# A change to a kernel

A Trainium2 kernel in Tile for eight cores. Each change is traced through the code before it is run; then its result is given, and at the end why.

## The inputs

From the reference program:

~~~python
kernel_name = 'mk_adj_seq_d2_adj_r2_edc3fb'
~~~

The reference program's inputs, by name, type and shape, before any split over the cores:

~~~text
x: bfloat16 [64, 128, 256]
adj: bfloat16 [64, 128, 128]
L0_gnn_Wq: bfloat16 [256, 256]
L0_gnn_bq: bfloat16 [256]
L0_gnn_Wk: bfloat16 [256, 256]
L0_gnn_bk: bfloat16 [256]
L0_gnn_Wv: bfloat16 [256, 256]
L0_gnn_bv: bfloat16 [256]
L0_gnn_Wo: bfloat16 [256, 256]
L0_gnn_bo: bfloat16 [256]
L0_gnn_g1: bfloat16 [256]
L0_gnn_b1: bfloat16 [256]
L0_gnn_g2: bfloat16 [256]
L0_gnn_b2: bfloat16 [256]
L0_gnn_Wf1: bfloat16 [256, 1024]
L0_gnn_bf1: bfloat16 [1024]
L0_gnn_Wf2: bfloat16 [1024, 256]
L0_gnn_bf2: bfloat16 [256]
L1_gnn_W1: bfloat16 [256, 256]
L1_gnn_a_src1: bfloat16 [8, 32]
L1_gnn_a_dst1: bfloat16 [8, 32]
L1_gnn_g1: bfloat16 [256]
L1_gnn_b1: bfloat16 [256]
L1_gnn_W2: bfloat16 [256, 256]
L1_gnn_a_src2: bfloat16 [1, 256]
L1_gnn_a_dst2: bfloat16 [1, 256]
L1_gnn_g2: bfloat16 [256]
L1_gnn_b2: bfloat16 [256]
~~~

## The kernel

This version passes the check below.

~~~python
import math
import concourse.bass as bass
import concourse.tile as tile
from concourse import mybir
from concourse.libnrt import PhysicalAddress
from concourse.masks import make_identity
from concourse.replica_groups import get_dma_mask_from_physical, logical_to_physical_core_id
from concourse.kernels.custom_comms.operand import get_peer_info
BF = mybir.dt.bfloat16
F32 = mybir.dt.float32
AF = mybir.ActivationFunctionType
OP = mybir.AluOpType
AX = mybir.AxisListType
ET = mybir.EngineType
EIGHT = ("core_a", "core_b", "hbm")
G = 8
NP = 4
D = 256
H = 8
HD = 32
INV = 1.0 / math.sqrt(HD)
C0 = 0.0
C1 = 0.0
def input_shard_spec():
    return {"x": (EIGHT, None, None), "adj": (EIGHT, None, None)}
def kernel(tc, ins, outs):
    nc = tc.nc
    x, adj, out = ins["x"], ins["adj"], outs[0]
    from contextlib import ExitStack
    with ExitStack() as ctx:
        ctx.enter_context(nc.allow_low_precision(reason="bf16 activations"))
        ctx.enter_context(nc.allow_non_contiguous_dma(reason="small"))
        cst = ctx.enter_context(tc.tile_pool(name="cst", bufs=1))
        wk = ctx.enter_context(tc.tile_pool(name="wk", bufs=2))
        w4 = ctx.enter_context(tc.tile_pool(name="w4", bufs=4))
        sm = ctx.enter_context(tc.tile_pool(name="sm", bufs=8))
        ps = ctx.enter_context(tc.tile_pool(name="ps", bufs=8, space=bass.MemoryType.PSUM))
        dr = ctx.enter_context(tc.tile_pool(name="dr", bufs=4, space=bass.MemoryType.DRAM))
        def mm():
            return ps.tile([128, 512], F32, name="mm")
        def mmb():
            return ps.tile([128, 1024], BF, name="mm")
        cur = {"load": None, "insts": []}
        NS = mybir.DependencyInfo(mybir.DependencyClass.NoSync, mybir.DependencyReason.DATA)
        def phase(table, after=()):
            ld = nc.scalar.preload_act_table_set(table)
            for i in cur["insts"] + list(after):
                tc.add_manual_dep(ld.ins, i.ins.name, NS, reason="table phase")
            cur["load"], cur["insts"] = ld, []
        def act(**kw):
            i = nc.scalar.activation(**kw)
            if kw["func"] in (AF.Exp, AF.Ln, AF.Gelu):
                tc.add_manual_dep(i.ins, cur["load"].ins.name, NS, reason="table phase")
                cur["insts"].append(i)
            return i
        EXPS, GELU = "natural_log_exp_and_others", "gelu_and_others"
        phase(EXPS)
        res = cst.tile([128, 2, NP * 512], BF, name="res")
        xs = cst.tile([128, G, D], BF, name="xs")
        adjs = cst.tile([128, G, 128], BF, name="adjs")
        xr = x.rearrange("g p d -> p g d")
        nc.sync.dma_start(out=xs[:, 0:4], in_=xr[:, 0:4])
        row = {}
        prms = []
        vecs = [["L0_gnn_g1", "L0_gnn_b1", "L0_gnn_bq", "L0_gnn_bk", "L0_gnn_bv"],
                ["L0_gnn_g2", "L0_gnn_b2", "L0_gnn_bf1", "L1_gnn_g1", "L1_gnn_b1", "L1_gnn_g2", "L1_gnn_b2"]]
        for i, ns in enumerate(vecs):
            t = cst.tile([32, 128], BF, name=f"prm{i}")
            nc.vector.memset(t[:], 0.0)
            prms.append(t)
            r = 0
            for n in ns:
                row[n] = 32 * i + r
                r += 8 if n == "L0_gnn_bf1" else 2
        row["bf1"] = row["L0_gnn_bf1"]
        def vload(names):
            for n in names:
                i, r = divmod(row[n], 32)
                k = 8 if n == "L0_gnn_bf1" else 2
                nc.sync.dma_start(out=prms[i][r:r + k, :], in_=ins[n].rearrange("(c p) -> c p", p=128))
        def wload(n, cols, kt=2):
            t = cst.tile([128, kt, cols], BF, name="w_" + n)
            nc.sync.dma_start(out=t[:], in_=ins[n].rearrange("(k p) n -> p k n", p=128))
            return t
        vload(["L0_gnn_g1", "L0_gnn_b1"])
        wq = wload("L0_gnn_Wq", D)
        vload(["L0_gnn_bq", "L0_gnn_bk", "L0_gnn_bv"])
        wk_ = wload("L0_gnn_Wk", D)
        nc.sync.dma_start(out=xs[:, 4:8], in_=xr[:, 4:8])
        wv = wload("L0_gnn_Wv", D)
        nc.sync.dma_start(out=adjs[:], in_=adj.rearrange("g p m -> p g m"))
        wo = wload("L0_gnn_Wo", D)
        rows = cst.tile([1, 6, 256], BF, name="rows")
        nc.sync.dma_start(out=rows[:, 0, :], in_=ins["L0_gnn_bo"][:].unsqueeze(0))
        nc.sync.dma_start(out=rows[:, 1, :], in_=ins["L0_gnn_bf2"][:].unsqueeze(0))
        vload(vecs[1])
        wf1 = wload("L0_gnn_Wf1", 1024)
        wf2 = wload("L0_gnn_Wf2", D, kt=8)
        w1x = cst.tile([128, 2, 264], BF, name="w1x")
        nc.sync.dma_start(out=w1x[:, :, 0:256], in_=ins["L1_gnn_W1"].rearrange("(k p) n -> p k n", p=128))
        w2x = cst.tile([128, 2, 257], BF, name="w2x")
        nc.sync.dma_start(out=w2x[:, :, 0:256], in_=ins["L1_gnn_W2"].rearrange("(k p) n -> p k n", p=128))
        nc.sync.dma_start(out=rows[:, 2, :], in_=ins["L1_gnn_a_src1"].rearrange("h k -> (h k)").unsqueeze(0))
        nc.sync.dma_start(out=rows[:, 3, :], in_=ins["L1_gnn_a_dst1"].rearrange("h k -> (h k)").unsqueeze(0))
        nc.sync.dma_start(out=rows[:, 4, :], in_=ins["L1_gnn_a_src2"][:])
        nc.sync.dma_start(out=rows[:, 5, :], in_=ins["L1_gnn_a_dst2"][:])
        ident = cst.tile([128, 128], BF, name="ident")
        make_identity(nc, ident[:])
        ones = cst.tile([128, 128], BF, name="ones")
        nc.gpsimd.memset(ones[:], 1.0)
        eps0 = cst.tile([128, 1], F32, name="eps0")
        nc.gpsimd.memset(eps0[:], 1e-5)
        eps1 = cst.tile([128, 1], F32, name="eps1")
        nc.gpsimd.memset(eps1[:], 1e-6)
        cm0 = cst.tile([128, 1], F32, name="cm0")
        nc.gpsimd.memset(cm0[:], C0 - 1.0)
        cm1 = cst.tile([128, 1], F32, name="cm1")
        nc.gpsimd.memset(cm1[:], C1)
        pc = cst.tile([128, 64], F32, name="pc")
        def col(n, c):
            return pc[:, row[n] + c:row[n] + c + 1]
        def ln_stats(src, n, eps, act=act):
            st = sm.tile([128, n, 6], F32, name="lnst")
            mv = sm.tile([128, n, 2], F32, name="lnmv")
            for i, a in enumerate(src):
                nc.vector.bn_stats(out=st[:, i, :], in_=a)
            for i in range(n):
                nc.vector.bn_aggr(out=mv[:, i, :], in_=st[:, i, :])
            rs = sm.tile([128, n], F32, name="lnrs")
            act(out=rs[:], in_=mv[:, :, 1], func=AF.Ln, bias=eps[:], scale=1.0)
            act(out=rs[:], in_=rs[:], func=AF.Exp, scale=-0.5)
            nm = sm.tile([128, n], F32, name="lnnm")
            nc.vector.scalar_tensor_tensor(out=nm[:], in0=mv[:, :, 0], scalar=-1.0, in1=rs[:], op0=OP.mult, op1=OP.mult)
            return rs, nm
        def ln_steps(src, n, eps):
            st = sm.tile([128, n, 6], F32, name="lnst")
            mv = sm.tile([128, n, 2], F32, name="lnmv")
            for i, a in enumerate(src):
                nc.vector.bn_stats(out=st[:, i, :], in_=a)
            for i in range(n):
                nc.vector.bn_aggr(out=mv[:, i, :], in_=st[:, i, :])
            yield 0.42 * n + 0.15
            rs = sm.tile([128, n], F32, name="lnrs")
            act(out=rs[:], in_=mv[:, :, 1], func=AF.Ln, bias=eps[:], scale=1.0)
            act(out=rs[:], in_=rs[:], func=AF.Exp, scale=-0.5)
            nm = sm.tile([128, n], F32, name="lnnm")
            nc.vector.scalar_tensor_tensor(out=nm[:], in0=mv[:, :, 0], scalar=-1.0, in1=rs[:], op0=OP.mult, op1=OP.mult)
            yield 0.9
            return rs, nm
        def normalize(eng, dst, src, rs, nm, i):
            eng.tensor_scalar(out=dst, in0=src, scalar1=rs[:, i:i + 1], scalar2=nm[:, i:i + 1], op0=OP.mult, op1=OP.add)
        def transpose_affine(dst, xn, n, gname, bname, engs):
            pt = mmb()
            v = pt[:].rearrange("p (c t) -> p c t", c=2)
            for c in range(2):
                for i in range(n):
                    nc.tensor.transpose(v[:, c, i * 128:(i + 1) * 128], xn[:, i, c * 128:(c + 1) * 128], ident[:])
            for c in range(2):
                affine(engs[c], dst[:, c, :], v[:, c, 0:n * 128], col(gname, c), col(bname, c))
        def affine(e, dst, src, sc, bi):
            if e == "a":
                act(out=dst, in_=src, func=AF.Identity, bias=bi, scale=sc if sc is not None else 1.0)
            elif sc is None:
                nc.vector.tensor_scalar(out=dst, in0=src, scalar1=bi, scalar2=None, op0=OP.add)
            else:
                nc.vector.tensor_scalar(out=dst, in0=src, scalar1=sc, scalar2=bi, op0=OP.mult, op1=OP.add)
        def pcols(i):
            ptp = mmb()
            nc.tensor.transpose(ptp[:, 0:32], prms[i][:], ident[0:32, 0:32])
            nc.vector.tensor_copy(out=pc[:, 32 * i:32 * i + 32], in_=ptp[:, 0:32])
        pcols(0)
        qT = cst.tile([128, 2, 1024], BF, name="qT")
        kT = cst.tile([128, 2, 1024], BF, name="kT")
        V = cst.tile([128, G, H, 33], BF, name="V")
        nc.gpsimd.memset(V[:, :, :, 32:33], 1.0)
        m0 = cst.tile([128, G, 128], BF, name="m0")
        m1 = cst.tile([128, G, 128], BF, name="m1")
        bor = cst.tile([128, 256], BF, name="bor")
        bfr = cst.tile([128, 256], BF, name="bfr")
        def l0_proj(q):
            gs = range(4 * q, 4 * q + 4)
            rs, nm = yield from ln_steps([xs[:, g, :] for g in gs], 4, eps0)
            xn = wk.tile([128, 4, D], BF, name="xn")
            for i, g in enumerate(gs):
                normalize(nc.vector, xn[:, i, :], xs[:, g, :], rs, nm, i)
            yield 1.1
            nT = wk.tile([128, 2, 512], BF, name="nT")
            transpose_affine(nT, xn, 4, "L0_gnn_g1", "L0_gnn_b1", "vv")
            yield 1.6
            sl = slice(512 * q, 512 * q + 512)
            for w, dst, b, es in ((wq, qT, "L0_gnn_bq", "aa"), (wk_, kT, "L0_gnn_bk", "vv")):
                for c in range(2):
                    p = mm()
                    for k in range(2):
                        nc.tensor.matmul(p[:], lhsT=w[:, k, c * 128:(c + 1) * 128], rhs=nT[:, k, :], start=k == 0, stop=k == 1)
                    affine(es[c], dst[:, c, sl], p[:], None, col(b, c))
                    yield 0.5
            for i in range(0, 4, 2):
                p = mm()
                for j in range(2):
                    for k in range(2):
                        nc.tensor.matmul(p[:, j * 256:(j + 1) * 256], lhsT=nT[:, k, (i + j) * 128:(i + j + 1) * 128], rhs=wv[:, k, :], start=k == 0, stop=k == 1)
                g = 4 * q + i
                act(out=V[:, g:g + 2, :, 0:32], in_=p[:].rearrange("p (g h d) -> p g h d", g=2, h=H), func=AF.Copy)
                yield 0.5
        def masks():
            pt = mmb()
            for g in range(G):
                nc.tensor.transpose(pt[:, g * 128:(g + 1) * 128], adjs[:, g, :], ident[:])
            aT = pt[:].rearrange("p (g n) -> p g n", g=G)
            ew = w4.tile([128, 2, G, 128], BF, name="R")
            e0, w0 = ew[:, 0], ew[:, 1]
            act(out=e0, in_=aT, func=AF.Exp, bias=cm0[:], scale=2.0)
            nc.vector.tensor_scalar(out=w0, in0=aT, scalar1=0.75, scalar2=0.25, op0=OP.mult, op1=OP.add)
            nc.vector.tensor_tensor(out=m0[:], in0=e0, in1=w0, op=OP.mult)
            act(out=m1[:], in_=aT, func=AF.Exp, bias=cm1[:], scale=1.0)
        def rowbias():
            bvB = cst.tile([128, 2, 128], BF, name="bvB")
            for c in range(2):
                nc.vector.tensor_copy(out=bvB[:, c, :], in_=col("L0_gnn_bv", c).to_broadcast([128, 128]))
            p = mm()
            nc.tensor.matmul(p[:, 0:256], lhsT=ones[0:1, :], rhs=rows[:, 0, :], start=True, stop=False)
            for k in range(2):
                nc.tensor.matmul(p[:, 0:256], lhsT=bvB[:, k, :], rhs=wo[:, k, :], start=False, stop=k == 1)
            act(out=bor[:], in_=p[:, 0:256], func=AF.Copy)
            p2 = mm()
            nc.tensor.matmul(p2[:, 0:256], lhsT=ones[0:1, :], rhs=rows[:, 1, :], start=True, stop=True)
            act(out=bfr[:], in_=p2[:, 0:256], func=AF.Copy)
        def resid(q):
            for p in (2 * q, 2 * q + 1):
                nc.gpsimd.tensor_tensor(out=xb[:, 2 * p:2 * p + 2], in0=xs[:, 2 * p:2 * p + 2], in1=bor[:].unsqueeze(1).to_broadcast([128, 2, D]), op=OP.add)
        rD = cst.tile([128, G, H], F32, name="rD")
        xb = xs
        hid = cst.tile([128, G, D], BF, name="hid")
        hb = hid
        attn = cst.tile([128, G, D], BF, name="attn")
        attT = cst.tile([128, 2, 1024], BF, name="attT")
        Es = {}
        def l0_sc(p):
            g0 = 2 * p
            E = w4.tile([128, 2, 2, 2, 2, 128], BF, name="R")
            for half in range(2):
                sc = [mm(), mm()]
                for c in range(2):
                    for j in range(2):
                        for r_ in range(2):
                            rg = 2 * half + r_
                            rp = slice(32 * rg, 32 * rg + 32)
                            t = slice((g0 + j) * 128, (g0 + j + 1) * 128)
                            o = (c * 2 + j) * 128
                            nc.tensor.matmul(sc[r_][:, o:o + 128], lhsT=kT[rp, c, t], rhs=qT[rp, c, t], start=True, stop=True)
                for r_ in range(2):
                    act(out=E[:, half, r_].rearrange("p c g n -> p (c g n)"), in_=sc[r_][:], func=AF.Exp, scale=INV)
                yield 1.2
            Es[p] = E
        def l0_attn(p):
            g0 = 2 * p
            E = Es.pop(p)
            for half in range(2):
                Ev = E[:, half].rearrange("p r c g n -> p (r c) (g n)")
                nc.vector.tensor_tensor(out=Ev, in0=Ev, in1=m0[:, g0:g0 + 2, :].rearrange("p g n -> p (g n)").unsqueeze(1).to_broadcast([128, 4, 256]), op=OP.mult)
            yield 1.4
            for j in range(2):
                g = g0 + j
                o = mm()
                ov = o[:, 0:264].rearrange("p (h d) -> p h d", h=H)
                for h in range(H):
                    nc.tensor.matmul(ov[:, h, :], lhsT=E[:, (h % 4) // 2, h % 2, h // 4, j, :], rhs=V[:, g, h, :], start=True, stop=True)
                rd = rD[:, g, :]
                nc.vector.reciprocal(out=rd, in_=ov[:, :, 32])
                nc.vector.tensor_tensor(out=attn[:, g, :].rearrange("p (h d) -> p h d", h=H), in0=ov[:, :, 0:32], in1=rd.unsqueeze(2).to_broadcast([128, H, HD]), op=OP.mult)
            yield 1.3
            pt = mmb()
            v = pt[:].rearrange("p (c t) -> p c t", c=2)
            for c in range(2):
                for j in range(2):
                    nc.tensor.transpose(v[:, c, j * 128:(j + 1) * 128], attn[:, g0 + j, c * 128:(c + 1) * 128], ident[:])
            act(out=attT[:, :, g0 * 128:(g0 + 2) * 128], in_=v[:, :, 0:256], func=AF.Copy)
            yield 0.8
            o = mm()
            for j in range(2):
                for k in range(2):
                    nc.tensor.matmul(o[:, j * 256:(j + 1) * 256], lhsT=attT[:, k, (g0 + j) * 128:(g0 + j + 1) * 128], rhs=wo[:, k, :], start=k == 0, stop=k == 1)
            nc.vector.tensor_tensor(out=hid[:, g0:g0 + 2, :], in0=o[:].rearrange("p (g d) -> p g d", g=2), in1=xb[:, g0:g0 + 2, :], op=OP.add)
            yield 1.6
        h2T = cst.tile([128, 2, 1024], BF, name="h2T")
        def ffn_ln(p):
            g0 = 2 * p
            rs, nm = yield from ln_steps([hid[:, g0 + j, :] for j in range(2)], 2, eps0)
            xn = w4.tile([128, 2, D], BF, name="xn2")
            for j in range(2):
                normalize(nc.vector if p >= 2 else nc.gpsimd, xn[:, j, :], hid[:, g0 + j, :], rs, nm, j)
            yield 1.2
            transpose_affine(h2T[:, :, g0 * 128:(g0 + 2) * 128], xn, 2, "L0_gnn_g2", "L0_gnn_b2", "va")
            nc.gpsimd.tensor_tensor(out=hb[:, g0:g0 + 2, :], in0=hid[:, g0:g0 + 2, :], in1=bfr[:].unsqueeze(1).to_broadcast([128, 2, D]), op=OP.add)
            yield 1.3
        gT = cst.tile([128, 8, 1024], BF, name="gT")
        def ffn_up(q):
            sl = slice(512 * q, 512 * q + 512)
            for c in range(8):
                u = mm()
                for k in range(2):
                    nc.tensor.matmul(u[:], lhsT=wf1[:, k, c * 128:(c + 1) * 128], rhs=h2T[:, k, sl], start=k == 0, stop=k == 1)
                act(out=gT[:, c, sl], in_=u[:], func=AF.Gelu, bias=pc[:, row["bf1"] + c:row["bf1"] + c + 1])
                yield 0.57
        x3 = hid
        def ffn_down(p):
            g0 = 2 * p
            o = mm()
            for j in range(2):
                for c in range(8):
                    nc.tensor.matmul(o[:, j * 256:(j + 1) * 256], lhsT=gT[:, c, (g0 + j) * 128:(g0 + j + 1) * 128], rhs=wf2[:, c, :], start=c == 0, stop=c == 7)
            nc.vector.tensor_tensor(out=x3[:, g0:g0 + 2, :], in0=o[:].rearrange("p (g d) -> p g d", g=2), in1=hb[:, g0:g0 + 2, :], op=OP.add)
            yield 2.6
        ws2 = cst.tile([128, 2, 128], BF, name="ws2")
        wst = cst.tile([128, 2, 48], BF, name="wst")
        nc.gpsimd.memset(wst[:], 0.0)
        blk = cst.tile([48, 8, 128], BF, name="blk")
        sel = cst.tile([48, 8, 128], BF, name="sel")
        for o in (0, 32):
            nc.gpsimd.tensor_copy(out=blk[o:o + 16], in_=ident[o:o + 16, o:o + 8].unsqueeze(2).to_broadcast([16, 8, 128]))
            nc.gpsimd.tensor_copy(out=sel[o:o + 16], in_=ident[o:o + 16, o + 8:o + 16].unsqueeze(2).to_broadcast([16, 8, 128]))
        abs_ = cst.tile([128, 4, 256], BF, name="abs")
        def l1_weights():
            for i in range(2):
                ab = mm()
                nc.tensor.matmul(ab[:], lhsT=ones[0:1, :], rhs=rows[:, 2 + 2 * i:4 + 2 * i, :].rearrange("p a f -> p (a f)"), start=True, stop=True)
                act(out=abs_[:, 2 * i:2 * i + 2].rearrange("p a f -> p (a f)"), in_=ab[:], func=AF.Copy)
            yield 1.5
            tmp = w4.tile([128, 4, 2, 256], BF, name="R")
            red = cst.tile([128, 2, 2, 8], F32, name="wred")
            red2 = cst.tile([128, 2, 2], F32, name="wred2")
            for i in range(4):
                w = w1x if i < 2 else w2x
                nc.gpsimd.tensor_tensor(out=tmp[:, i], in0=w[:, :, 0:256], in1=abs_[:, i, :].unsqueeze(1).to_broadcast([128, 2, 256]), op=OP.mult)
            yield 5.0
            for i in range(2):
                nc.vector.tensor_reduce(out=red[:, i], in_=tmp[:, i].rearrange("p k (h d) -> p k h d", h=H), axis=AX.X, op=OP.add)
                nc.vector.tensor_reduce(out=red2[:, i], in_=tmp[:, 2 + i], axis=AX.X, op=OP.add)
            yield 2.8
            nc.vector.tensor_copy(out=w1x[:, :, 256:264], in_=red[:, 1])
            for o in (0, 32):
                nc.vector.tensor_copy(out=wst[:, :, o:o + 8], in_=red[:, 1])
                nc.vector.tensor_copy(out=wst[:, :, o + 8:o + 16], in_=red[:, 0])
            nc.vector.tensor_copy(out=w2x[:, :, 256:257], in_=red2[:, 1].unsqueeze(2))
            for k in range(2):
                nc.vector.tensor_copy(out=ws2[:, k, :], in_=red2[:, 0, k:k + 1].to_broadcast([128, 128]))
            yield 1.0
        H1 = cst.tile([128, G, H, 33], BF, name="H1")
        H2 = cst.tile([128, G, 257], BF, name="H2")
        x4 = attn
        snd = [cst.tile([128, 512], BF, name=f"snd{p}") for p in range(NP)]
        rts = {}
        def l1_a1(p):
            g0 = 2 * p
            rs, nm = yield from ln_steps([x3[:, g0 + j, :] for j in range(2)], 2, eps1)
            xn = w4.tile([128, 2, D], BF, name="xn3")
            for j in range(2):
                normalize(nc.gpsimd, xn[:, j, :], x3[:, g0 + j, :], rs, nm, j)
            yield 1.2
            nT = w4.tile([128, 2, 256], BF, name="nT3")
            transpose_affine(nT, xn, 2, "L1_gnn_g1", "L1_gnn_b1", "aa")
            yield 1.3
            sr = mm()
            for k in range(2):
                nc.tensor.matmul(sr[0:48, 0:256], lhsT=wst[:, k, :], rhs=nT[:, k, :], start=k == 0, stop=k == 1)
            rt = w4.tile([48, 256], BF, name="rt")
            act(out=rt[:], in_=sr[0:48, 0:256], func=AF.Copy)
            yield 0.6
            for j in range(2):
                hp = mm()
                for k in range(2):
                    nc.tensor.matmul(hp[:, 0:264], lhsT=nT[:, k, j * 128:(j + 1) * 128], rhs=w1x[:, k, :], start=k == 0, stop=k == 1)
                act(out=H1[:, g0 + j, :, 32], in_=hp[:, 256:264], func=AF.Exp)
                nc.vector.tensor_tensor(out=H1[:, g0 + j, :, 0:32], in0=hp[:, 0:256].rearrange("p (h d) -> p h d", h=H),
                                        in1=H1[:, g0 + j, :, 32:33].to_broadcast([128, H, HD]), op=OP.mult)
            yield 1.2
            rts[p] = rt
        def l1_a2(p):
            g0 = 2 * p
            rt = rts[p]
            R = w4.tile([128, 2, 8, 128], BF, name="R")
            kp = [slice(32 * j, 32 * j + 16) for j in range(2)]
            for hh in range(2):
                hs = slice(4 * hh, 4 * hh + 4)
                bs = [mm(), mm()]
                for j in range(2):
                    nc.tensor.matmul(bs[j][:], lhsT=rt[kp[j], j * 128:(j + 1) * 128], rhs=blk[kp[j], hs, :].rearrange("p h n -> p (h n)"), start=True, stop=False)
                for h in range(4):
                    for j in range(2):
                        nc.tensor.matmul(bs[j][:, h * 128:(h + 1) * 128], lhsT=sel[kp[j], 4 * hh + h, :], rhs=rt[kp[j], j * 128:(j + 1) * 128], start=False, stop=h == 3)
                for j in range(2):
                    act(out=R[:, j, hs].rearrange("p h n -> p (h n)"), in_=bs[j][:], func=AF.Exp, scale=-0.8)
                yield 1.3
            for j in range(2):
                nc.vector.tensor_scalar(out=R[:, j], in0=R[:, j], scalar1=1.0, scalar2=None, op0=OP.max)
                nc.vector.tensor_tensor(out=R[:, j], in0=R[:, j], in1=m1[:, g0 + j, :].unsqueeze(1).to_broadcast([128, 8, 128]), op=OP.mult)
                yield 1.0
            for j in range(2):
                g = g0 + j
                o = mm()
                ov = o[:, 0:264].rearrange("p (h d) -> p h d", h=H)
                for h in range(H):
                    nc.tensor.matmul(ov[:, h, :], lhsT=R[:, j, h, :], rhs=H1[:, g, h, :], start=True, stop=True)
                rd = sm.tile([128, H], F32, name="rd1")
                nc.vector.reciprocal(out=rd[:], in_=ov[:, :, 32])
                t = w4.tile([128, H, HD], BF, name="att1")
                nc.vector.tensor_tensor(out=t[:], in0=ov[:, :, 0:32], in1=rd[:].unsqueeze(2).to_broadcast([128, H, HD]), op=OP.mult)
                nc.gpsimd.tensor_tensor(out=x4[:, g, :], in0=t[:].rearrange("p h d -> p (h d)"), in1=x3[:, g, :], op=OP.add)
                yield 1.2
        def l1_b(p):
            g0 = 2 * p
            rs, nm = yield from ln_steps([x4[:, g0 + j, :] for j in range(2)], 2, eps1)
            xn = w4.tile([128, 2, D], BF, name="xn4")
            for j in range(2):
                normalize(nc.gpsimd, xn[:, j, :], x4[:, g0 + j, :], rs, nm, j)
            yield 1.2
            nT = w4.tile([128, 2, 256], BF, name="nT4")
            transpose_affine(nT, xn, 2, "L1_gnn_g2", "L1_gnn_b2", "aa")
            yield 1.3
            vp = mm()
            for k in range(2):
                nc.tensor.matmul(vp[:, 0:256], lhsT=ws2[:, k, :], rhs=nT[:, k, :], start=k == 0, stop=k == 1)
            V2 = w4.tile([128, 2, 128], BF, name="V2")
            act(out=V2[:].rearrange("p g n -> p (g n)"), in_=vp[:, 0:256], func=AF.Exp, scale=-0.8)
            yield 0.5
            A2 = sm.tile([128, 2], F32, name="A2")
            C2 = sm.tile([128, 2], F32, name="C2")
            R = w4.tile([128, 2, 128], BF, name="R2")
            for j in range(2):
                hp = mm()
                for k in range(2):
                    nc.tensor.matmul(hp[:, 0:257], lhsT=nT[:, k, j * 128:(j + 1) * 128], rhs=w2x[:, k, :], start=k == 0, stop=k == 1)
                act(out=A2[:, j:j + 1], in_=hp[:, 256:257], func=AF.Exp)
                act(out=C2[:, j:j + 1], in_=hp[:, 256:257], func=AF.Exp, scale=-0.8)
                act(out=H2[:, g0 + j, 0:256], in_=hp[:, 0:256], func=AF.Copy, scale=A2[:, j:j + 1])
                nc.gpsimd.tensor_copy(out=H2[:, g0 + j, 256:257], in_=A2[:, j:j + 1])
                nc.vector.tensor_scalar(out=R[:, j, :], in0=V2[:, j, :], scalar1=C2[:, j:j + 1], scalar2=1.0, op0=OP.mult, op1=OP.max)
            yield 1.0
            nc.vector.tensor_tensor(out=R[:], in0=R[:], in1=m1[:, g0:g0 + 2, :], op=OP.mult)
            for j in range(2):
                g = g0 + j
                o = mm()
                nc.tensor.matmul(o[:, 0:257], lhsT=R[:, j, :], rhs=H2[:, g, :], start=True, stop=True)
                rd = sm.tile([128, 1], F32, name="rd2")
                nc.vector.reciprocal(out=rd[:], in_=o[:, 256:257])
                nc.vector.scalar_tensor_tensor(out=res[:, 0, p * 512 + j * 256:p * 512 + (j + 1) * 256], in0=o[:, 0:256], scalar=rd[:], in1=x4[:, g, :], op0=OP.mult, op1=OP.add)
                yield 0.8
        gv = []
        viol = cst.tile([128, 4], BF, name="viol")
        cnt = cst.tile([128, 4], F32, name="cnt")
        nc.vector.memset(cnt[:], 0.0)
        def guard_weights():
            av = adjs[:].rearrange("p g m -> p (g m)")
            far = w4.tile([128, G * 128], BF, name="R")
            nc.gpsimd.tensor_scalar(out=far[:], in0=av, scalar1=-2.35, scalar2=None, op0=OP.add)
            nc.gpsimd.tensor_tensor(out=far[:], in0=far[:], in1=far[:], op=OP.mult)
            yield 4.5
            mx = cst.tile([128, 1], F32, name="gmx")
            nc.vector.tensor_reduce(out=mx[:], in_=far[:], axis=AX.X, op=OP.max)
            nc.vector.tensor_scalar(out=mx[:], in0=mx[:], scalar1=2.65 * 2.65, scalar2=None, op0=OP.is_le)
            nc.vector.tensor_scalar(out=cnt[:, 1:2], in0=mx[:], scalar1=-1.0, scalar2=1.0, op0=OP.mult, op1=OP.add)
            yield 2.6
            wc = cst.tile([128, 2, 18], BF, name="gwc")
            nc.gpsimd.tensor_copy(out=wc[:, :, 0:16], in_=wst[:, :, 0:16])
            nc.gpsimd.tensor_copy(out=wc[:, :, 16:17], in_=w2x[:, :, 256:257])
            nc.gpsimd.tensor_copy(out=wc[:, :, 17:18], in_=ws2[:, :, 0:1])
            sq = cst.tile([128, 2, 2, 18], BF, name="gsq")
            for k in range(2):
                for (lo, hi, gn, bn) in ((0, 16, "L1_gnn_g1", "L1_gnn_b1"), (16, 18, "L1_gnn_g2", "L1_gnn_b2")):
                    nc.gpsimd.tensor_scalar(out=sq[:, k, 0, lo:hi], in0=wc[:, k, lo:hi], scalar1=col(gn, k), scalar2=None, op0=OP.mult)
                    nc.gpsimd.tensor_scalar(out=sq[:, k, 1, lo:hi], in0=wc[:, k, lo:hi], scalar1=col(bn, k), scalar2=None, op0=OP.mult)
                nc.gpsimd.tensor_tensor(out=sq[:, k, 0], in0=sq[:, k, 0], in1=sq[:, k, 0], op=OP.mult)
            yield 1.6
            p = mm()
            for k in range(2):
                nc.tensor.matmul(p[0:1, 0:36], lhsT=ones[:, 0:1], rhs=sq[:, k].rearrange("p a c -> p (a c)"), start=k == 0, stop=k == 1)
            bd = cst.tile([1, 3, 18], F32, name="gbd")
            nc.vector.tensor_copy(out=bd[:, 0:2].rearrange("p a c -> p (a c)"), in_=p[0:1, 0:36])
            yield 0.6
            nc.vector.tensor_tensor(out=bd[:, 1], in0=bd[:, 1], in1=bd[:, 1], op=OP.mult)
            nc.vector.tensor_scalar(out=bd[:, 1], in0=bd[:, 1], scalar1=21.0, scalar2=None, op0=OP.mult)
            nc.vector.scalar_tensor_tensor(out=bd[:, 0], in0=bd[:, 0], scalar=1.05 * 256, in1=bd[:, 1], op0=OP.mult, op1=OP.add)
            for (lo, hi, lim) in ((0, 8, 24.0), (8, 16, 70.0), (16, 17, 24.0), (17, 18, 70.0)):
                nc.vector.tensor_scalar(out=bd[:, 2, lo:hi], in0=bd[:, 0, lo:hi], scalar1=lim * lim, scalar2=None, op0=OP.is_le)
            nc.vector.tensor_reduce(out=cnt[0:1, 2:3], in_=bd[:, 2], axis=AX.X, op=OP.add)
            nc.vector.tensor_scalar(out=cnt[0:1, 2:3], in0=cnt[0:1, 2:3], scalar1=-1.0, scalar2=18.0, op0=OP.mult, op1=OP.add)
            yield 1.5
        def guard():
            dv = rD[:].rearrange("p g h -> p (g h)")
            t0 = cst.tile([128, 64], F32, name="gt0")
            nc.vector.tensor_scalar(out=t0[:], in0=dv, scalar1=1e25, scalar2=None, op0=OP.is_le)
            nc.vector.scalar_tensor_tensor(out=t0[:], in0=dv, scalar=1e-25, in1=t0[:], op0=OP.is_ge, op1=OP.mult)
            nc.vector.tensor_reduce(out=cnt[:, 0:1], in_=t0[:], axis=AX.X, op=OP.add)
            nc.vector.tensor_scalar(out=cnt[:, 0:1], in0=cnt[:, 0:1], scalar1=-1.0, scalar2=64.0, op0=OP.mult, op1=OP.add)
            yield 0.8
            nc.vector.tensor_copy(out=viol[:], in_=cnt[:])
            yield 0.3
            p2 = mm()
            nc.tensor.matmul(p2[0:1, 0:4], lhsT=ones[:, 0:1], rhs=viol[:], start=True, stop=True)
            yield 0.4
            tot = cst.tile([1, 1], F32, name="gtot")
            nc.vector.tensor_reduce(out=tot[:], in_=p2[0:1, 0:4], axis=AX.X, op=OP.add)
            flg = cst.tile([1, 1], mybir.dt.int32, name="flg")
            nc.vector.tensor_scalar(out=flg[:], in0=tot[:], scalar1=-0.5, scalar2=None, op0=OP.is_gt)
            gv.append(nc.values_load(flg[0:1, 0:1], min_val=0, max_val=1))
            yield 0.5
        def guarded():
            with tc.tile_pool(name="sl", bufs=1) as sl:
                with tc.If(gv[0] > 0, preferred_fallthrough_block=False):
                    with tc.For_i(0, G, 1) as g:
                        slow(sl, g)
        joined = cst.tile([128, 1], BF, name="joined")
        nc.gpsimd.memset(res[:, 1, 0:1], 0.0)
        def slow(sl, g):
            A = nc.scalar.activation
            t = bass.ds(g * 128, 128)
            def norm(src, eps, gn, bn):
                rs, nm = ln_stats([src], 1, eps, A)
                xn = sl.tile([128, 1, D], BF, name="s_xn")
                normalize(nc.vector, xn[:, 0, :], src, rs, nm, 0)
                nT = sl.tile([128, 2, 128], BF, name="s_nT")
                transpose_affine(nT, xn, 1, gn, bn, "vv")
                return nT
            def soft(l, a, wgt, out, rhs):
                mx = sm.tile([128, 1], F32, name="s_mx")
                nc.vector.tensor_reduce(out=mx[:], in_=l[:], axis=AX.X, op=OP.max)
                nc.vector.tensor_scalar(out=mx[:], in0=mx[:], scalar1=-1.0, scalar2=None, op0=OP.mult)
                e = sl.tile([128, 128], F32, name="s_e")
                A(out=e[:], in_=l[:], func=AF.Exp, bias=mx[:], scale=1.0)
                z = sm.tile([128, 2], F32, name="s_z")
                nc.vector.tensor_reduce(out=z[:, 0:1], in_=e[:], axis=AX.X, op=OP.add)
                if wgt is not None:
                    nc.vector.tensor_tensor(out=e[:], in0=e[:], in1=wgt, op=OP.mult)
                    nc.vector.tensor_reduce(out=z[:, 1:2], in_=e[:], axis=AX.X, op=OP.add)
                    nc.vector.tensor_scalar(out=z[:, 0:1], in0=z[:, 0:1], scalar1=1e-6, scalar2=None, op0=OP.mult)
                    nc.vector.tensor_tensor(out=z[:, 0:1], in0=z[:, 0:1], in1=z[:, 1:2], op=OP.max)
                nc.vector.reciprocal(out=z[:, 0:1], in_=z[:, 0:1])
                w = sl.tile([128, 128], BF, name="s_w")
                nc.vector.tensor_scalar(out=w[:], in0=e[:], scalar1=z[:, 0:1], scalar2=None, op0=OP.mult)
                pt = mmb()
                nc.tensor.transpose(pt[:, 0:128], w[:], ident[:])
                wT = sl.tile([128, 128], BF, name="s_wT")
                nc.vector.tensor_copy(out=wT[:], in_=pt[:, 0:128])
                n = rhs.shape[-1]
                o = mm()
                nc.tensor.matmul(o[:, 0:n], lhsT=wT[:], rhs=rhs, start=True, stop=True)
                nc.vector.tensor_copy(out=out, in_=o[:, 0:n])
            l = sl.tile([128, 128], F32, name="s_l")
            a2 = sl.tile([128, 128], F32, name="s_a2")
            aw = sl.tile([128, 128], F32, name="s_aw")
            ag_ = sl.tile([128, 128], BF, name="s_ag")
            nc.vector.tensor_copy(out=ag_[:].unsqueeze(1), in_=adjs[:, bass.ds(g, 1), :])
            ag = ag_[:]
            Vg = sl.tile([128, H, 33], BF, name="s_V")
            nc.vector.tensor_copy(out=Vg[:].unsqueeze(1), in_=V[:, bass.ds(g, 1), :, :])
            xg = sl.tile([128, D], BF, name="s_xg")
            nc.vector.tensor_copy(out=xg[:].unsqueeze(1), in_=xb[:, bass.ds(g, 1), :])
            qg = sl.tile([128, 2, 2, 128], BF, name="s_q")
            nc.vector.tensor_copy(out=qg[:, 0], in_=qT[:, :, t])
            nc.vector.tensor_copy(out=qg[:, 1], in_=kT[:, :, t])
            nc.vector.tensor_scalar(out=a2[:], in0=ag, scalar1=2.0, scalar2=-1.0, op0=OP.mult, op1=OP.add)
            nc.vector.tensor_scalar(out=aw[:], in0=ag, scalar1=0.75, scalar2=0.25, op0=OP.mult, op1=OP.add)
            at = sl.tile([128, D], BF, name="s_at")
            for h in range(H):
                rp, c = slice(32 * (h % 4), 32 * (h % 4) + 32), h // 4
                o = mm()
                nc.tensor.matmul(o[:, 0:128], lhsT=qg[rp, 0, c, :], rhs=qg[rp, 1, c, :], start=True, stop=True)
                nc.vector.scalar_tensor_tensor(out=l[:], in0=o[:, 0:128], scalar=INV, in1=a2[:], op0=OP.mult, op1=OP.add)
                soft(l, None, aw[:], at[:, h * 32:(h + 1) * 32], Vg[:, h, 0:32])
            pt = mmb()
            for c in range(2):
                nc.tensor.transpose(pt[:, c * 128:(c + 1) * 128], at[:, c * 128:(c + 1) * 128], ident[:])
            aT = sl.tile([128, 2, 128], BF, name="s_aT")
            nc.vector.tensor_copy(out=aT[:].rearrange("p c n -> p (c n)"), in_=pt[:, 0:256])
            o = mm()
            for k in range(2):
                nc.tensor.matmul(o[:, 0:256], lhsT=aT[:, k, :], rhs=wo[:, k, :], start=k == 0, stop=k == 1)
            hs = sl.tile([128, D], BF, name="s_h")
            nc.vector.tensor_tensor(out=hs[:], in0=o[:, 0:256], in1=xg[:], op=OP.add)
            nT = norm(hs[:], eps0, "L0_gnn_g2", "L0_gnn_b2")
            nc.vector.tensor_tensor(out=hs[:], in0=hs[:], in1=bfr[:], op=OP.add)
            gs = sl.tile([128, 8, 128], BF, name="s_g")
            for c in range(8):
                u = mm()
                for k in range(2):
                    nc.tensor.matmul(u[:, 0:128], lhsT=wf1[:, k, c * 128:(c + 1) * 128], rhs=nT[:, k, :], start=k == 0, stop=k == 1)
                A(out=gs[:, c, :], in_=u[:, 0:128], func=AF.Gelu, bias=pc[:, row["bf1"] + c:row["bf1"] + c + 1])
            o = mm()
            for c in range(8):
                nc.tensor.matmul(o[:, 0:256], lhsT=gs[:, c, :], rhs=wf2[:, c, :], start=c == 0, stop=c == 7)
            nc.vector.tensor_tensor(out=hs[:], in0=o[:, 0:256], in1=hs[:], op=OP.add)
            idf = sl.tile([128, 128], F32, name="s_id")
            nc.vector.tensor_copy(out=idf[:], in_=ident[:])
            def gat(w, src, gn, bn, nh, asrc, adst, dst):
                nT = norm(src, eps1, gn, bn)
                o = mm()
                for k in range(2):
                    nc.tensor.matmul(o[:, 0:256], lhsT=nT[:, k, :], rhs=w[:, k, 0:256], start=k == 0, stop=k == 1)
                hh = sl.tile([128, D], BF, name="s_hh")
                nc.vector.tensor_copy(out=hh[:], in_=o[:, 0:256])
                st = sl.tile([128, 2, nh], F32, name=f"s_st{nh}")
                tb = sl.tile([128, D], F32, name="s_tb")
                for i, av in enumerate((asrc, adst)):
                    nc.vector.tensor_tensor(out=tb[:], in0=o[:, 0:256], in1=av, op=OP.mult)
                    nc.vector.tensor_reduce(out=st[:, i, :], in_=tb[:].rearrange("p (h d) -> p h d", h=nh), axis=AX.X, op=OP.add)
                dd = D // nh
                for h in range(nh):
                    nc.vector.tensor_copy(out=l[:], in_=st[:, 1, h:h + 1].to_broadcast([128, 128]))
                    p = mm()
                    nc.tensor.matmul(p[:, 0:128], lhsT=l[:], rhs=idf[:], start=True, stop=True)
                    u = sl.tile([128, 128], F32, name="s_u")
                    nc.vector.tensor_scalar(out=u[:], in0=p[:, 0:128], scalar1=st[:, 0, h:h + 1], scalar2=None, op0=OP.add)
                    nc.vector.scalar_tensor_tensor(out=u[:], in0=u[:], scalar=0.2, in1=u[:], op0=OP.mult, op1=OP.max)
                    nc.vector.tensor_tensor(out=u[:], in0=u[:], in1=ag, op=OP.add)
                    soft(u, None, None, at[:, h * dd:(h + 1) * dd], hh[:, h * dd:(h + 1) * dd])
                nc.vector.tensor_tensor(out=dst, in0=at[:], in1=src, op=OP.add)
            x4s = sl.tile([128, D], BF, name="s_x4")
            gat(w1x, hs[:], "L1_gnn_g1", "L1_gnn_b1", H, abs_[:, 0, :], abs_[:, 1, :], x4s[:])
            gat(w2x, x4s[:], "L1_gnn_g2", "L1_gnn_b2", 1, abs_[:, 2, :], abs_[:, 3, :], res[:, 1, bass.ds(g * 256, 256)])
        def select(p):
            return nc.vector.tensor_copy(out=snd[p][:].unsqueeze(1), in_=res[:, bass.ds(gv[0], 1), p * 512:(p + 1) * 512])
        import heapq
        def one(f, *a):
            def g():
                f(*a)
                yield 0.0
            return g
        def merge(streams):
            done, heap, waiting, n = {}, [], list(streams), 0
            def release():
                nonlocal n
                for st in list(waiting):
                    name, f, args, start, after = st
                    if all(x in done for x in after):
                        waiting.remove(st)
                        t = max([start] + [done[x] for x in after])
                        heapq.heappush(heap, (t, n, name, f(*args)))
                        n += 1
            release()
            while heap:
                t, i, name, g = heapq.heappop(heap)
                try:
                    heapq.heappush(heap, (t + next(g), i, name, g))
                except StopIteration:
                    done[name] = t
                    release()
            assert not waiting, waiting
        def branch(table):
            guarded()
            phase(table, after=[nc.vector.tensor_copy(out=joined[:], in_=res[:, 1, 0:1])])
        def lag(f, d):
            def g(*a):
                yield d
                yield from f(*a)
            return g
        S = []
        S.append(("proj0", l0_proj, (0,), 0, []))
        S.append(("proj1", l0_proj, (1,), 3, []))
        S.append(("masks", one(masks), (), 4, []))
        S.append(("rowbias", one(rowbias), (), 7, []))
        S.append(("resid0", one(resid, 0), (), 0, ["proj0", "rowbias"]))
        S.append(("resid1", one(resid, 1), (), 0, ["proj1", "rowbias"]))
        S.append(("pcols1", one(pcols, 1), (), 10, []))
        S.append(("w1", l1_weights, (), 9, ["pcols1"]))
        S.append(("gw", guard_weights, (), 0, ["w1"]))
        for p in range(NP):
            q = p // 2
            S.append((f"sc{p}", l0_sc, (p,), 8 + 2.2 * p, [f"proj{q}"]))
            S.append((f"attn{p}", l0_attn, (p,), 8 + 2.2 * p + 2 * q, [f"sc{p}", "masks", f"resid{q}"]))
            S.append((f"ln{p}", ffn_ln, (p,), 0, [f"attn{p}", "pcols1"] + (["expsA"] if q else [])))
            S.append((f"down{p}", ffn_down, (p,), 0, [f"up{q}"] + ([f"down{p - 1}"] if p % 2 else [])))
            S.append((f"a1{p}", lag(l1_a1, 2.5 * p), (p,), 0, [f"down{p}", "w1", "expsB"]))
            S.append((f"a2{p}", l1_a2, (p,), 0, [f"a1{p}", "expsB"]))
            S.append((f"b{p}", l1_b, (p,), 0, [f"a2{p}", "expsB"]))
            S.append((f"sel{p}", one(select, p), (), 0, [f"b{p}"]))
        S.append(("geluA", one(phase, GELU), (), 0, ["sc0", "sc1", "sc2", "sc3", "ln0", "ln1"]))
        S.append(("up0", ffn_up, (0,), 0, ["geluA"]))
        S.append(("expsA", one(phase, EXPS), (), 0, ["up0"]))
        S.append(("guard", guard, (), 0, ["attn3", "gw"]))
        S.append(("geluB", one(branch, GELU), (), 0, ["ln2", "ln3", "guard"]))
        S.append(("up1", ffn_up, (1,), 0, ["geluB"]))
        S.append(("expsB", one(phase, EXPS), (), 0, ["up1"]))
        merge(S)
        recv = cst.tile([128, NP, 8, 512], BF, name="recv")
        outv = out.rearrange("(r c g) p d -> c p r g d", r=8, c=NP)
        with tc.collective(replica_groups=[list(range(8))], shared_outs=[recv[:]], sems=NP) as cc:
            for k in range(NP):
                for arm in tc.SwitchCoreId([ET.Pool, ET.SP], n=128):
                    r = arm.logical % 8
                    dst = logical_to_physical_core_id(arm.logical - r)
                    if r == 0:
                        if k == 0:
                            cc.wait_entry_barrier(synchronizes=[recv[:]])
                        cnt = sum(bin(get_dma_mask_from_physical(logical_to_physical_core_id(arm.logical + q), dst)).count("1") for q in range(1, 8))
                        nc.sync.dma_start(out=outv[k, :, 0], in_=snd[k][:].rearrange("p (g d) -> p g d", g=2))
                        cc.wait_inc(cc.sems[k], cnt, acquire=[recv[:, k]])
                        for q in range(1, 8):
                            nc.sync.dma_start(out=outv[k, :, q], in_=recv[:, k, q, :].rearrange("p (g d) -> p g d", g=2))
                    else:
                        info = get_peer_info(arm.pa, PhysicalAddress.from_phys(dst, node_id=arm.pa.node_id))
                        cc.remote_dma(recv[:, k, r, :], snd[k][:], remote_sem=cc.sems[k], pid=info.peer_pid, routing_id=info.peer_routing_id, dma_engine_mask=info.peer_dma_mask)
~~~

## The check

Each version is built for the chip and then run in the instruction-level simulator with its race detector on. The run must end, and the outputs must be finite and agree with the reference within bounds. A version can fail by a data race, a semaphore race, a deadlock, NaN or inf, wrong values, a read of memory that it has not written, or a refusal by the build. The simulator fills memory that was never written with NaN and refuses most reads of bytes that still belong to an earlier tile. Tile gives a tile its slot at its first write; tiles of one tag take their slots in the order in which the code first writes them, while other ready work may be reordered; a deadlock over slots is found when the kernel is built.

## Change 1, to the kernel above

~~~diff
--- before.py
+++ after.py
@@ -514,53 +514,56 @@
         nc.gpsimd.memset(res[:, 1, 0:1], 0.0)
         def slow(sl, g):
             A = nc.scalar.activation
+            P = nc.gpsimd
+            def acopy(out, in_):
+                A(out=out, in_=in_, func=AF.Copy)
             t = bass.ds(g * 128, 128)
             def norm(src, eps, gn, bn):
                 rs, nm = ln_stats([src], 1, eps, A)
                 xn = sl.tile([128, 1, D], BF, name="s_xn")
-                normalize(nc.vector, xn[:, 0, :], src, rs, nm, 0)
+                normalize(P, xn[:, 0, :], src, rs, nm, 0)
                 nT = sl.tile([128, 2, 128], BF, name="s_nT")
-                transpose_affine(nT, xn, 1, gn, bn, "vv")
+                transpose_affine(nT, xn, 1, gn, bn, "aa")
                 return nT
             def soft(l, a, wgt, out, rhs):
                 mx = sm.tile([128, 1], F32, name="s_mx")
                 nc.vector.tensor_reduce(out=mx[:], in_=l[:], axis=AX.X, op=OP.max)
-                nc.vector.tensor_scalar(out=mx[:], in0=mx[:], scalar1=-1.0, scalar2=None, op0=OP.mult)
+                P.tensor_scalar(out=mx[:], in0=mx[:], scalar1=-1.0, scalar2=None, op0=OP.mult)
                 e = sl.tile([128, 128], F32, name="s_e")
                 A(out=e[:], in_=l[:], func=AF.Exp, bias=mx[:], scale=1.0)
                 z = sm.tile([128, 2], F32, name="s_z")
                 nc.vector.tensor_reduce(out=z[:, 0:1], in_=e[:], axis=AX.X, op=OP.add)
                 if wgt is not None:
-                    nc.vector.tensor_tensor(out=e[:], in0=e[:], in1=wgt, op=OP.mult)
+                    P.tensor_tensor(out=e[:], in0=e[:], in1=wgt, op=OP.mult)
                     nc.vector.tensor_reduce(out=z[:, 1:2], in_=e[:], axis=AX.X, op=OP.add)
-                    nc.vector.tensor_scalar(out=z[:, 0:1], in0=z[:, 0:1], scalar1=1e-6, scalar2=None, op0=OP.mult)
-                    nc.vector.tensor_tensor(out=z[:, 0:1], in0=z[:, 0:1], in1=z[:, 1:2], op=OP.max)
+                    P.tensor_scalar(out=z[:, 0:1], in0=z[:, 0:1], scalar1=1e-6, scalar2=None, op0=OP.mult)
+                    P.tensor_tensor(out=z[:, 0:1], in0=z[:, 0:1], in1=z[:, 1:2], op=OP.max)
                 nc.vector.reciprocal(out=z[:, 0:1], in_=z[:, 0:1])
                 w = sl.tile([128, 128], BF, name="s_w")
-                nc.vector.tensor_scalar(out=w[:], in0=e[:], scalar1=z[:, 0:1], scalar2=None, op0=OP.mult)
+                P.tensor_scalar(out=w[:], in0=e[:], scalar1=z[:, 0:1], scalar2=None, op0=OP.mult)
                 pt = mmb()
                 nc.tensor.transpose(pt[:, 0:128], w[:], ident[:])
                 wT = sl.tile([128, 128], BF, name="s_wT")
-                nc.vector.tensor_copy(out=wT[:], in_=pt[:, 0:128])
+                acopy(wT[:], pt[:, 0:128])
                 n = rhs.shape[-1]
                 o = mm()
                 nc.tensor.matmul(o[:, 0:n], lhsT=wT[:], rhs=rhs, start=True, stop=True)
-                nc.vector.tensor_copy(out=out, in_=o[:, 0:n])
+                acopy(out, o[:, 0:n])
             l = sl.tile([128, 128], F32, name="s_l")
             a2 = sl.tile([128, 128], F32, name="s_a2")
             aw = sl.tile([128, 128], F32, name="s_aw")
             ag_ = sl.tile([128, 128], BF, name="s_ag")
-            nc.vector.tensor_copy(out=ag_[:].unsqueeze(1), in_=adjs[:, bass.ds(g, 1), :])
+            P.tensor_copy(out=ag_[:].unsqueeze(1), in_=adjs[:, bass.ds(g, 1), :])
             ag = ag_[:]
             Vg = sl.tile([128, H, 33], BF, name="s_V")
-            nc.vector.tensor_copy(out=Vg[:].unsqueeze(1), in_=V[:, bass.ds(g, 1), :, :])
+            P.tensor_copy(out=Vg[:].unsqueeze(1), in_=V[:, bass.ds(g, 1), :, :])
             xg = sl.tile([128, D], BF, name="s_xg")
-            nc.vector.tensor_copy(out=xg[:].unsqueeze(1), in_=xb[:, bass.ds(g, 1), :])
+            P.tensor_copy(out=xg[:].unsqueeze(1), in_=xb[:, bass.ds(g, 1), :])
             qg = sl.tile([128, 2, 2, 128], BF, name="s_q")
-            nc.vector.tensor_copy(out=qg[:, 0], in_=qT[:, :, t])
-            nc.vector.tensor_copy(out=qg[:, 1], in_=kT[:, :, t])
-            nc.vector.tensor_scalar(out=a2[:], in0=ag, scalar1=2.0, scalar2=-1.0, op0=OP.mult, op1=OP.add)
-            nc.vector.tensor_scalar(out=aw[:], in0=ag, scalar1=0.75, scalar2=0.25, op0=OP.mult, op1=OP.add)
+            P.tensor_copy(out=qg[:, 0], in_=qT[:, :, t])
+            P.tensor_copy(out=qg[:, 1], in_=kT[:, :, t])
+            P.tensor_scalar(out=a2[:], in0=ag, scalar1=2.0, scalar2=-1.0, op0=OP.mult, op1=OP.add)
+            P.tensor_scalar(out=aw[:], in0=ag, scalar1=0.75, scalar2=0.25, op0=OP.mult, op1=OP.add)
             at = sl.tile([128, D], BF, name="s_at")
             for h in range(H):
                 rp, c = slice(32 * (h % 4), 32 * (h % 4) + 32), h // 4
@@ -572,14 +575,14 @@
             for c in range(2):
                 nc.tensor.transpose(pt[:, c * 128:(c + 1) * 128], at[:, c * 128:(c + 1) * 128], ident[:])
             aT = sl.tile([128, 2, 128], BF, name="s_aT")
-            nc.vector.tensor_copy(out=aT[:].rearrange("p c n -> p (c n)"), in_=pt[:, 0:256])
+            acopy(aT[:].rearrange("p c n -> p (c n)"), pt[:, 0:256])
             o = mm()
             for k in range(2):
                 nc.tensor.matmul(o[:, 0:256], lhsT=aT[:, k, :], rhs=wo[:, k, :], start=k == 0, stop=k == 1)
             hs = sl.tile([128, D], BF, name="s_h")
             nc.vector.tensor_tensor(out=hs[:], in0=o[:, 0:256], in1=xg[:], op=OP.add)
             nT = norm(hs[:], eps0, "L0_gnn_g2", "L0_gnn_b2")
-            nc.vector.tensor_tensor(out=hs[:], in0=hs[:], in1=bfr[:], op=OP.add)
+            P.tensor_tensor(out=hs[:], in0=hs[:], in1=bfr[:], op=OP.add)
             gs = sl.tile([128, 8, 128], BF, name="s_g")
             for c in range(8):
                 u = mm()
@@ -591,14 +594,14 @@
                 nc.tensor.matmul(o[:, 0:256], lhsT=gs[:, c, :], rhs=wf2[:, c, :], start=c == 0, stop=c == 7)
             nc.vector.tensor_tensor(out=hs[:], in0=o[:, 0:256], in1=hs[:], op=OP.add)
             idf = sl.tile([128, 128], F32, name="s_id")
-            nc.vector.tensor_copy(out=idf[:], in_=ident[:])
+            P.tensor_copy(out=idf[:], in_=ident[:])
             def gat(w, src, gn, bn, nh, asrc, adst, dst):
                 nT = norm(src, eps1, gn, bn)
                 o = mm()
                 for k in range(2):
                     nc.tensor.matmul(o[:, 0:256], lhsT=nT[:, k, :], rhs=w[:, k, 0:256], start=k == 0, stop=k == 1)
                 hh = sl.tile([128, D], BF, name="s_hh")
-                nc.vector.tensor_copy(out=hh[:], in_=o[:, 0:256])
+                acopy(hh[:], o[:, 0:256])
                 st = sl.tile([128, 2, nh], F32, name=f"s_st{nh}")
                 tb = sl.tile([128, D], F32, name="s_tb")
                 for i, av in enumerate((asrc, adst)):
@@ -606,15 +609,16 @@
                     nc.vector.tensor_reduce(out=st[:, i, :], in_=tb[:].rearrange("p (h d) -> p h d", h=nh), axis=AX.X, op=OP.add)
                 dd = D // nh
                 for h in range(nh):
-                    nc.vector.tensor_copy(out=l[:], in_=st[:, 1, h:h + 1].to_broadcast([128, 128]))
+                    P.tensor_copy(out=l[:], in_=st[:, 1, h:h + 1].to_broadcast([128, 128]))
                     p = mm()
                     nc.tensor.matmul(p[:, 0:128], lhsT=l[:], rhs=idf[:], start=True, stop=True)
                     u = sl.tile([128, 128], F32, name="s_u")
-                    nc.vector.tensor_scalar(out=u[:], in0=p[:, 0:128], scalar1=st[:, 0, h:h + 1], scalar2=None, op0=OP.add)
-                    nc.vector.scalar_tensor_tensor(out=u[:], in0=u[:], scalar=0.2, in1=u[:], op0=OP.mult, op1=OP.max)
-                    nc.vector.tensor_tensor(out=u[:], in0=u[:], in1=ag, op=OP.add)
+                    A(out=u[:], in_=p[:, 0:128], func=AF.Identity, bias=st[:, 0, h:h + 1], scale=1.0)
+                    P.tensor_scalar(out=l[:], in0=u[:], scalar1=0.2, scalar2=None, op0=OP.mult)
+                    P.tensor_tensor(out=u[:], in0=u[:], in1=l[:], op=OP.max)
+                    P.tensor_tensor(out=u[:], in0=u[:], in1=ag, op=OP.add)
                     soft(u, None, None, at[:, h * dd:(h + 1) * dd], hh[:, h * dd:(h + 1) * dd])
-                nc.vector.tensor_tensor(out=dst, in0=at[:], in1=src, op=OP.add)
+                P.tensor_tensor(out=dst, in0=at[:], in1=src, op=OP.add)
             x4s = sl.tile([128, D], BF, name="s_x4")
             gat(w1x, hs[:], "L1_gnn_g1", "L1_gnn_b1", H, abs_[:, 0, :], abs_[:, 1, :], x4s[:])
             gat(w2x, x4s[:], "L1_gnn_g2", "L1_gnn_b2", 1, abs_[:, 2, :], abs_[:, 3, :], res[:, 1, bass.ds(g * 256, 256)])
~~~

### Trace

1. Hunks, in the diff's order.
- `slow` gains `P = nc.gpsimd` and `acopy`, an ACT Copy.
- `norm`: `normalize` moves from DVE to Pool on `s_xn`; `transpose_affine` moves from "vv" to "aa" on one `mm` bank.
- `soft`: the negate of `s_mx`, the weighting of `s_e`, two steps on `s_z` and the write of `s_w` move to Pool; the PSUM reads of `pt` and `o` move to ACT.
- Setup: `s_ag`, `s_V`, `s_xg`, `s_q`, `s_a2`, `s_aw` are written by Pool, several with a `bass.ds` source.
- `s_aT` and `s_hh` copies move to ACT; `hs + bfr` and `s_id` move to Pool.
- `gat`: the `l` broadcast goes to Pool; the score add becomes ACT Identity with a bias; the leaky ReLU becomes two Pool steps that use `l` as scratch; the final sum into `dst` goes to Pool.
- No tile, tag, pool size, semaphore or collective line is altered.

2. Does the changed code run at all? `flg` is `tot > -0.5`. The three counted `cnt` columns are violation counts and the fourth is zero, so `tot` is 0 or more in any ordinary run and `flg` is 1. Then `tc.If(gv[0] > 0)` is taken, and `select` copies `res[:, bass.ds(gv[0], 1), ...]`, row 1. The slow path therefore produces the output, and every changed line counts.

3. Does any Pool instruction now touch PSUM? The Trainium skill's PSUM page says that GpSimd can neither read nor write it. The Pool operands are:
- `xn`, `src` (`hs[:]` or `x4s[:]`), `rs`, `nm`, `mx`, `e`, `wgt` = `aw`, `z`, `w`: pools `sl` and `sm`.
- `adjs`, `V`, `xb`, `qT`, `kT`, `ident`, `bfr`, `res`: pool `cst`.
- `ag_`, `Vg`, `xg`, `qg`, `a2`, `idf`, `l`, `st`, `u`, `at`: pool `sl`.
All are SBUF. Each changed PSUM read (`pt[:, 0:128]`, `o[:, 0:n]`, `pt[:, 0:256]`, `o[:, 0:256]`, `p[:, 0:128]`, and those in `transpose_affine`) went to ACT, through `A`, `acopy` or `act`. The remaining sums `in0=o[:, 0:256]` stay on `nc.vector`. No illegal Pool operand arises.

4. Are the ACT forms legal? `acopy(wT[:], pt[:, 0:128])` reads bf16 PSUM and writes bf16 SBUF; ScalarE may read any dtype there. `acopy(out, o[:, 0:n])` has shapes [128,32] to [128,32] for eight heads, and [128,256] for the one-head `gat`. `A(out=u[:], in_=p[:, 0:128], func=AF.Identity, bias=st[:, 0, h:h + 1], scale=1.0)` takes a [128,1] fp32 bias from a [128,2,nh] tile, and ACTIVATE computes `func(scale*in+bias)`, equal to the old add. For "aa", `affine` passes `col` APs of `pc`, [128,1] fp32, as scale and bias. These close.

5. Do the added ACT instructions upset the activation tables? `transpose_affine` uses the `act` wrapper, which records an instruction only for Exp, Ln or Gelu, so Identity adds no phase edge. Copy and identity are among the cheap functions that the ScalarE page puts in every set, so whichever set Exp, Ln or Gelu left active holds them. The order of Exp, Ln and Gelu in the loop body is unchanged; its first ACT operation is still the Exp of the first `soft`.

6. Does the scratch use of `l` destroy something live? First `gat`, h=0: Pool writes `l` from `st[:, 1, 0:1]`; the matmul reads `l` as lhsT; ACT writes `u` from `p`; Pool then writes `l = 0.2*u`. That write follows the matmul both by Tile's WAR tracking and through the chain matmul, `p`, `u`, `l`. Then `u = max(u, l)`, then `u + ag`. Head 1 begins with a full rewrite of `l`. Head 7 and the single head of the second `gat` are the same. No line reads the old `l` after the scratch write, since `soft` receives `u`. The value is max(u, 0.2u), identical to the old fused instruction.

7. In the eight attention heads, is `l` passed to `soft` safely? DVE writes `l`, DVE reduces it to `mx`, Pool negates `mx`, ACT reads `l` with `bias=mx`. Head 1's DVE write to `l` waits for ACT's Exp read, tracked on the tile. For `z`, DVE writes column 0, DVE writes column 1, Pool scales column 0, Pool takes the max, DVE inverts. Every column is written before it is read. In the `wgt is None` case column 1 is neither written nor read.

8. Can ACT and DVE now collide on one PSUM bank? In `gat`, `acopy(hh[:], o[:, 0:256])` and the DVE products `in0=o[:, 0:256]` both read `o`, and no data edge orders them. The PSUM page counts read against read as a collision. Tile serializes any same-bank pair of two engines within one tensor, and `o` is one tile. In "aa" both affines run on ACT, so there is one reader. Elsewhere in `slow` each PSUM tile has one reader engine. This closes.

9. Can Pool read stale bytes from its own previous instruction? The GPSIMD page warns of a read of partitions that another core wrote. Each Pool pair here (`ag_` then `a2`; `l` then `u`; `z` then `z`) keeps the same 128 partitions on both sides, so each core reads its own 16. Tile also generates the semaphores.

10. Slots: the tile calls stay in the same order. With bufs=1, `s_u` of head h+1 is first written by ACT after head h's `u` was last read by its Exp. `s_e`, `s_w` and `s_wT` chain likewise. At most a few `mm` tiles live at once out of eight: in `gat`, `o` ends before the head loop and `p` ends at the Identity. Changing engines introduces no cycle.

11. Dynamic operands on Pool: `adjs[:, bass.ds(g, 1), :]` runs g = 0, 3, 7 inside 8 groups; `qT[:, :, t]` ends at 7*128+128 = 1024; `res[:, 1, bass.ds(g*256, 256)]` ends at 2048 = NP*512. All are within bounds. Whether every engine holds the loop value is not printed, but `tc.For_i` is described with an all-engine back edge, and the builder lowers expressions per engine.

12. Result hand-off: `res[:, 1]` is now written by Pool rather than DVE, while DVE reads it in `joined` and `select`. These are tracked accesses on one tile, so Tile orders them across the two engines. The earlier `nc.gpsimd.memset(res[:, 1, 0:1], 0.0)` is already ordered before the loop's write by the same tracking. Across iterations the back-edge barrier separates g=0 from g=1.

13. Precision and mixed dtypes: `u` fp32 plus `ag` bf16 on Pool, and `e` fp32 times a pointer scalar into bf16, keep the dtypes of the old DVE forms; the GPSIMD page says that the ordinary elementwise path computes in fp32. Max as a Pool `tensor_tensor` operation is not listed, but the page names add/mul/max among elementwise work that merely runs slower there. Values stay within rounding.

14. No fault was found. The riskiest new access is the ACT copy of `o` in `gat` beside the DVE products on the same bank; it is closed by `o = mm()` being one tile whose two-engine accesses Tile serializes. The next risk is Pool's `dst` write into `res` with a register offset, closed by tile tracking. The forecast is a pass.

Verdict before the run: it passes the check (chance of passing: 89 in 100).

### Result

The version was refused by the build.

~~~text
AssertionError: tensor_tensor on nc.gpsimd: max with in0 dt.float32, in1 dt.float32 and out dt.float32 has no Pool-engine datapath: with a floating-point out the Pool engine runs only pow, or add, subtract and mult on floating-point inputs (neuron-cc: NCC_IBIR766 "the Pool engine only supports pow/add/subtract/mult for float TensorTensor", or NCC_IXCG966 / NCC_IXCG083 when in0 is a 32- or 64-bit integer); use nc.vector.tensor_tensor
~~~

## Trying a fix

The build refuses a `tensor_tensor` on `nc.gpsimd` with `max`, where `in0`, `in1` and `out` are all float32. With a floating-point output, Pool's `tensor_tensor` runs only pow, or add, subtract and mult on floating-point inputs. The change wrote two such lines: in `soft`, the max of `z[:, 0:1]` and `z[:, 1:2]`, and in `gat`, the max of `u` and `l`. All of these tiles are `F32`, so the message fits both. The attention heads call `soft` with `aw` before `gat` is reached, so the `z` line is likely the one reported, and the `u` line would be refused next. Step 13 noticed that max was not listed but let it through. The repair can put both maxima on an engine that has them as a `tensor_tensor`, which `nc.vector` does; the neighbouring mult and add steps can stay on Pool.

~~~diff
--- before.py
+++ after.py
@@ -538,5 +538,5 @@
                     nc.vector.tensor_reduce(out=z[:, 1:2], in_=e[:], axis=AX.X, op=OP.add)
                     P.tensor_scalar(out=z[:, 0:1], in0=z[:, 0:1], scalar1=1e-6, scalar2=None, op0=OP.mult)
-                    P.tensor_tensor(out=z[:, 0:1], in0=z[:, 0:1], in1=z[:, 1:2], op=OP.max)
+                    nc.vector.tensor_tensor(out=z[:, 0:1], in0=z[:, 0:1], in1=z[:, 1:2], op=OP.max)
                 nc.vector.reciprocal(out=z[:, 0:1], in_=z[:, 0:1])
                 w = sl.tile([128, 128], BF, name="s_w")
@@ -616,5 +616,5 @@
                     A(out=u[:], in_=p[:, 0:128], func=AF.Identity, bias=st[:, 0, h:h + 1], scale=1.0)
                     P.tensor_scalar(out=l[:], in0=u[:], scalar1=0.2, scalar2=None, op0=OP.mult)
-                    P.tensor_tensor(out=u[:], in0=u[:], in1=l[:], op=OP.max)
+                    nc.vector.tensor_tensor(out=u[:], in0=u[:], in1=l[:], op=OP.max)
                     P.tensor_tensor(out=u[:], in0=u[:], in1=ag, op=OP.add)
                     soft(u, None, None, at[:, h * dd:(h + 1) * dd], hh[:, h * dd:(h + 1) * dd])
~~~

Both maxima move to the engine that the message names, and every `tensor_tensor` left on `P` is an add or a mult. The operands and values stay the same, no tile is added, and Tile orders the new hops between Pool and DVE. What remains is a fault that the refusal hid: the Pool add of float32 `u` and bfloat16 `ag`, or the Pool accesses with a register offset. Neither has a printed rule against it, so a pass is likely. Chance of passing: 88 in 100.

The patched version passed the check.

The run confirms that no other refusal or wrong value was hidden behind the two maxima; the patched version was not run on a chip. The patch cures the fault for the check. It gives up only the Pool placement of those two operations, and the 0.2 product stays on Pool with `l` as scratch. The kernel's original fused `nc.vector` line would be another place to mend the second. The run tested both edits together, neither alone.

## Why change 1 failed

The operator and the dtypes decide the case, apart from where the operands lie: with a floating-point output, Pool's two-tensor instruction has only pow, or add, subtract and mult on floating-point inputs. The rule comes from the build's message. Before the change both maxima ran on `nc.vector`, one as a `tensor_tensor` and one as the second operator of a `scalar_tensor_tensor`, so the rule never applied to them.

On a chip. The build refuses this version, so no program exists and nothing reaches a chip.

The trace in hindsight. Step 13 met the deciding line and closed it wrongly: "Max as a Pool `tensor_tensor` operation is not listed, but the page names add/mul/max among elementwise work that merely runs slower there." The Trainium skill's GPSIMD page advises VectorE for "Elementwise add/mul/max on a tile" and gives a rate for 2-input work. That row is advice on the choice of engine, and slower was taken for legal.

Step 3 tested the Pool operands for memory space only, never for operator and dtype. Steps 6 and 7 followed the values through both max lines without asking whether Pool has the operation. Step 14 then named two other accesses as the riskiest and left out the Pool max, which step 13 had just found unlisted.

The kernel before the change held a hint, though not the rule: its Pool `tensor_tensor` calls use only `OP.add` and `OP.mult`, while every tensor-with-tensor max is on `nc.vector`. The patched version returns to that division for the maxima.

To carry over. When a change moves a two-tensor operation to `nc.gpsimd`, check the operator against the dtypes of output and inputs as well as the memory: with a floating-point output the build accepts only pow, or add, subtract and mult on floating-point inputs, so a two-tensor max with such an output cannot run on Pool; `nc.vector` has it.
